# The attention phase's test of the FFN weights' low parts, and the weight path it selects in the FFN phase

A Trainium2 kernel in raw Bass, reviewed for correctness before it was run.

## The reference

~~~python
import numpy as np
import jax
import jax.numpy as jnp
def _softmax(x, axis=-1):
    return jax.nn.softmax(x, axis=axis)
def _gelu(x):
    return jax.nn.gelu(x, approximate=True)
def _silu(x):
    return jax.nn.silu(x)
def _sigmoid(x):
    return jax.nn.sigmoid(x)
def _layernorm(x, axis=-1, eps=1e-05):
    m = jnp.mean(x, axis=axis, keepdims=True)
    v = jnp.var(x, axis=axis, keepdims=True)
    return (x - m) / jnp.sqrt(v + eps)
def _scatter_add(tgt, idx, src, axis=0):
    return tgt.at[idx].add(src)
def _segment_sum(src, seg, n):
    return jax.ops.segment_sum(src, seg, n)
kernel_name = 'mk_seq_postln_d1_jaxref_r4_3ed2c7'
def setup_inputs(seed: int=0):
    np.random.seed(seed)
    _w = jnp.asarray
    def _L0_attn_setup():
        import jax, jax.numpy as jnp
        import numpy as np
        N_EMBD = 512
        N_HEADS = 16
        HEAD_DIM = N_EMBD // N_HEADS
        THETA = 10000.0
        def _rope_tables(seq_len, head_dim):
            inv = 1.0 / THETA ** (jnp.arange(0, head_dim, 2, dtype=jnp.float32) / head_dim)
            pos = jnp.arange(seq_len, dtype=jnp.float32)
            freqs = jnp.outer(pos, inv)
            return (jnp.cos(freqs)[None, :, None, :], jnp.sin(freqs)[None, :, None, :])
        def _apply_rope(t, cos, sin):
            B, S, H, D = t.shape
            tr = t.reshape(B, S, H, D // 2, 2)
            x0, x1 = (tr[..., 0], tr[..., 1])
            r0 = x0 * cos - x1 * sin
            r1 = x0 * sin + x1 * cos
            return jnp.stack([r0, r1], axis=-1).reshape(B, S, H, D)
        key = jax.random.key(seed)
        ks = jax.random.split(key, 9)
        B, S, E = (4, 512, N_EMBD)
        scale = 1.0 / np.sqrt(E)
        inp = {'x': jax.random.normal(ks[0], (B, S, E), dtype=jnp.float32), 'Wq': jax.random.normal(ks[1], (E, E), dtype=jnp.float32) * scale, 'bq': jnp.zeros((E,), dtype=jnp.float32), 'Wk': jax.random.normal(ks[2], (E, E), dtype=jnp.float32) * scale, 'bk': jnp.zeros((E,), dtype=jnp.float32), 'Wv': jax.random.normal(ks[3], (E, E), dtype=jnp.float32) * scale, 'bv': jnp.zeros((E,), dtype=jnp.float32), 'Wo': jax.random.normal(ks[4], (E, E), dtype=jnp.float32) * scale, 'bo': jnp.zeros((E,), dtype=jnp.float32)}
        return inp
    _L0_attn_in = _L0_attn_setup()
    def _L0_ffn_setup():
        import jax, jax.numpy as jnp
        import numpy as np
        HIDDEN = 512
        INTER = 1408
        B, S = (2, 512)
        def _ternary(key, shape):
            return jax.random.randint(key, shape, -1, 2).astype(jnp.float32)
        key = jax.random.key(seed)
        ks = jax.random.split(key, 7)
        x = jax.random.normal(ks[0], (B, S, HIDDEN), dtype=jnp.float32)
        gate_w = _ternary(ks[1], (INTER, HIDDEN))
        up_w = _ternary(ks[2], (INTER, HIDDEN))
        down_w = _ternary(ks[3], (HIDDEN, INTER))
        gate_s = jax.random.uniform(ks[4], (INTER,), minval=0.01, maxval=0.1, dtype=jnp.float32)
        up_s = jax.random.uniform(ks[5], (INTER,), minval=0.01, maxval=0.1, dtype=jnp.float32)
        down_s = jax.random.uniform(ks[6], (HIDDEN,), minval=0.01, maxval=0.1, dtype=jnp.float32)
        return {'x': x, 'gate_w': gate_w, 'up_w': up_w, 'down_w': down_w, 'gate_s': gate_s, 'up_s': up_s, 'down_s': down_s}
    _L0_ffn_in = _L0_ffn_setup()
    _d = {'L0_attn_x': _L0_attn_in['x'], 'L0_attn_Wq': _L0_attn_in['Wq'], 'L0_attn_bq': _L0_attn_in['bq'], 'L0_attn_Wk': _L0_attn_in['Wk'], 'L0_attn_bk': _L0_attn_in['bk'], 'L0_attn_Wv': _L0_attn_in['Wv'], 'L0_attn_bv': _L0_attn_in['bv'], 'L0_attn_Wo': _L0_attn_in['Wo'], 'L0_attn_bo': _L0_attn_in['bo'], 'L0_ffn_gate_w': _L0_ffn_in['gate_w'], 'L0_ffn_up_w': _L0_ffn_in['up_w'], 'L0_ffn_down_w': _L0_ffn_in['down_w'], 'L0_ffn_gate_s': _L0_ffn_in['gate_s'], 'L0_ffn_up_s': _L0_ffn_in['up_s'], 'L0_ffn_down_s': _L0_ffn_in['down_s']}
    _x0 = _d['L0_attn_x']
    _d['L0_attn_x'] = jax.random.normal(jax.random.fold_in(jax.random.key(seed), 1), (8, 1024, 512), dtype=_x0.dtype)
    del _x0
    return _d
def reference(L0_attn_x, L0_attn_Wq, L0_attn_bq, L0_attn_Wk, L0_attn_bk, L0_attn_Wv, L0_attn_bv, L0_attn_Wo, L0_attn_bo, L0_ffn_gate_w, L0_ffn_up_w, L0_ffn_down_w, L0_ffn_gate_s, L0_ffn_up_s, L0_ffn_down_s):
    def _L0_attn_ref(x, Wq, bq, Wk, bk, Wv, bv, Wo, bo):
        import jax, jax.numpy as jnp
        import numpy as np
        N_EMBD = 512
        N_HEADS = 16
        HEAD_DIM = N_EMBD // N_HEADS
        THETA = 10000.0
        def _rope_tables(seq_len, head_dim):
            inv = 1.0 / THETA ** (jnp.arange(0, head_dim, 2, dtype=jnp.float32) / head_dim)
            pos = jnp.arange(seq_len, dtype=jnp.float32)
            freqs = jnp.outer(pos, inv)
            return (jnp.cos(freqs)[None, :, None, :], jnp.sin(freqs)[None, :, None, :])
        def _apply_rope(t, cos, sin):
            B, S, H, D = t.shape
            tr = t.reshape(B, S, H, D // 2, 2)
            x0, x1 = (tr[..., 0], tr[..., 1])
            r0 = x0 * cos - x1 * sin
            r1 = x0 * sin + x1 * cos
            return jnp.stack([r0, r1], axis=-1).reshape(B, S, H, D)
        B, S, E = x.shape
        H, D = (N_HEADS, HEAD_DIM)
        q = (x @ Wq.T + bq).reshape(B, S, H, D)
        k = (x @ Wk.T + bk).reshape(B, S, H, D)
        v = (x @ Wv.T + bv).reshape(B, S, H, D)
        cos, sin = _rope_tables(S, D)
        q = _apply_rope(q, cos, sin)
        k = _apply_rope(k, cos, sin)
        qk = jnp.einsum('bshd,bstd->bsht', q, k) / jnp.sqrt(jnp.float32(D))
        att = jax.nn.softmax(qk, axis=-1)
        out = jnp.einsum('bsht,bstd->bshd', att, v)
        out = jnp.swapaxes(out, 1, 2).reshape(B, S, E)
        return out @ Wo.T + bo
    def _L0_ffn_ref(x, gate_w, up_w, down_w, gate_s, up_s, down_s):
        import jax, jax.numpy as jnp
        import numpy as np
        HIDDEN = 512
        INTER = 1408
        B, S = (2, 512)
        def _ternary(key, shape):
            return jax.random.randint(key, shape, -1, 2).astype(jnp.float32)
        b, s, h = x.shape
        xf = x.reshape(b * s, h)
        g = jnp.einsum('th,ih->ti', xf, gate_w) * gate_s
        u = jnp.einsum('th,ih->ti', xf, up_w) * up_s
        hdn = jax.nn.silu(g) * u
        out = jnp.einsum('ti,hi->th', hdn, down_w) * down_s
        return out.reshape(b, s, -1)
    x = L0_attn_x
    x = _layernorm(x + _L0_attn_ref(x, L0_attn_Wq, L0_attn_bq, L0_attn_Wk, L0_attn_bk, L0_attn_Wv, L0_attn_bv, L0_attn_Wo, L0_attn_bo), axis=-1)
    x = _layernorm(x + _L0_ffn_ref(x, L0_ffn_gate_w, L0_ffn_up_w, L0_ffn_down_w, L0_ffn_gate_s, L0_ffn_up_s, L0_ffn_down_s), axis=-1)
    return x
_drawn_inputs = setup_inputs
def setup_inputs(seed=0):
    import zlib
    import numpy as np
    out = dict(_drawn_inputs(seed))
    spreads = {'L0_attn_bq': (0.0, 0.1),
     'L0_attn_bk': (0.0, 0.1),
     'L0_attn_bv': (0.0, 0.1),
     'L0_attn_bo': (0.0, 0.1)}
    factors = {}
    for name, (base, spread) in spreads.items():
        noise = np.random.default_rng([zlib.crc32(name.encode()), seed]).standard_normal(out[name].shape)
        drawn = base * np.exp(spread * noise) if base else spread * noise
        out[name] = jnp.asarray(drawn.astype(out[name].dtype))
    for name, factor in factors.items():
        out[name] = (out[name] * factor).astype(out[name].dtype)
    return out
~~~

## The kernel before

This version passed the check below.

Parts that the change does not touch are left out, as marked.

~~~python
from contextlib import ExitStack
import concourse.bass as bass
from concourse import mybir
ALU = mybir.AluOpType
ACT = mybir.ActivationFunctionType
AX = mybir.AxisListType
F32 = mybir.dt.float32
F32R = mybir.dt.float32r
P = 128
E = 512
H = 16
D = E // H
KE = E // P
C = 4
B4 = 4
A8 = 8
I = B4 * A8
Q32 = 32
INTER = 1408
NJ = INTER // P
CHUNK = 2 * KE * P + E
FFN = NJ * CHUNK
EPS = 1e-5
SCALE = float(D) ** -0.5
# ... lines 25 to 36 left out
def tile_of(i, u, lag, count):
    m, half, par = 2 * i + (u - lag), i + (u - lag) // 2, (u - lag) % 2
    if isinstance(m, int) and not 0 <= m < count:
        return None
    return m, half, par
class Shared:
    def __init__(self, nc, ctx):
        def sb(name, shape, dt=F32):
            return ctx.enter_context(nc.sbuf_tensor(name, shape, dt))
        def sem(name):
            return ctx.enter_context(nc.semaphore(name))
        self.inexact = sb("inexact", [P, 1], mybir.dt.int32)
        self.wide = sb("wide", [P, 2, 4, E])
        self.w_hi = sb("w_hi", [P, 4, KE * E], F32R)
# ... lines 51 to 53 left out
        self.banks = [ctx.enter_context(nc.psum_tensor(name, [P, E], F32)) for name in ("bank_0", "bank_1")]
# ... lines 55 to 92 left out
def attention_phase(nc, shared, x_cols, x_rows, rope, w_qkvo, biases, ffn_w, scales, down_s, eye, head_mask, x1,
                    x1_cols, ffn_hi, ffn_lo):
    TILES = x_cols.shape[0]
    LAGS = 8
    SLABS = TILES // 2
    SLAB = FFN // SLABS
    assert SLAB * SLABS == FFN
    with ExitStack() as ctx:
        def sb(name, shape, dt=F32):
            return ctx.enter_context(nc.sbuf_tensor(name, shape, dt))
        def bank(name):
            return ctx.enter_context(nc.psum_tensor(name, [P, E], F32))
        def sem(name):
            return ctx.enter_context(nc.semaphore(name))
# ... lines 107 to 145 left out
        lo_top = sb("lo_top", [P, SLABS])
        lo_top1 = sb("lo_top1", [P, 2])
        ps_qkv = shared.banks + [bank("ps_v")]
        ps_s, ps_p, ps_vt, ps_a, ps_o = bank("ps_s"), bank("ps_p"), bank("ps_vt"), bank("ps_a"), bank("ps_o")
# ... lines 150 to 392 left out
                    at_least(act, av_done, n - 1)
                    act.activation(v8[:, par].rearrange("p b r -> p (b r)"), ps_vt[:, :], ACT.Copy)\
                        .then_inc(v8_done, 1)
            steps(act, step, LAGS, TILES, LAGS)
        @block.gpsimd
        def _(pool):
            pool.wait_ge(xhi_done, 1)
            pool.tensor_tensor(xc_lo[:, 0], xc[:, 0], xc_hi[:, 0].bitcast(F32), ALU.subtract).then_inc(xlo_done, 1)
            pool.memset(kX[:, :, :, :], 0.0).then_inc(kX_zeroed, 1)
            pool.memset(power[:, :], -0.5).then_inc(power_set, 1)
            pool.wait_ge(power_set, 1)
            def step(i, u):
                if t := tile_of(i, u, 0, TILES):
                    n, half, par = t
                    if not (isinstance(n, int) and n == 0):
                        pool.wait_ge(xhi_done, n + 1)
                        pool.tensor_tensor(xc_lo[:, par], xc[:, par], xc_hi[:, par].bitcast(F32), ALU.subtract)\
                            .then_inc(xlo_done, 1)
                if isinstance(i, int) and 2 * i + u == TILES + 1:
                    pool.wait_ge(proj_done[2], TILES)
                    for t in range(4):
                        pool.wait_ge(shared.xThi_done, t + 1)
                        pool.tensor_tensor(shared.columns_lo(0)[:, t], shared.first_columns()[:, t],
                                           shared.columns_hi(0)[:, t].bitcast(F32), ALU.subtract)\
                            .then_inc(shared.xTlo_done, 1)
                if t := tile_of(i, u, 4, TILES):
                    n, half, par = t
                    if isinstance(n, int) and n == 0:
                        pool.wait_ge(const_loaded, 16 * 6)
                    pool.wait_ge(res_loaded[par], 16 * (half + 1))
                    at_least(pool, y_done, n - 1)
                    pool.tensor_tensor(res_bo[:, par], res[:, par], bias[:, 3], ALU.add).then_inc(res_added, 1)
                if t := tile_of(i, u, 5, TILES):
                    n, half, par = t
                    pool.wait_ge(aggr_done, n + 1)
                    pool.tensor_tensor(rstd[:, par:par + 1], mean_var[:, par, 1:2], power[:, :], ALU.pow)\
                        .then_inc(rstd_ready, 1)
                if t := tile_of(i, u, 1, TILES):
                    n, half, par = t
                    pool.wait_ge(rot_loaded[par], 16 * (half + 1))
                    for w in range(2):
                        pool.wait_ge(biased[w], n + 1)
                        at_least(pool, rotated[w], n)
                        pool.tensor_tensor(qk_cos[:, w].rearrange("p (h d) -> p h d", h=H),
                                           qk_in[:, w].rearrange("p (h d) -> p h d", h=H),
                                           rot[:, par, 0].unsqueeze(1).to_broadcast([P, H, D]), ALU.mult)\
                            .then_inc(cos_done[w], 1)
                    pool.wait_ge(cos_done[0], n + 1)
                    pool.wait_ge(sin_done[0], n + 1)
                    at_least(pool, turned[0], n)
                    pool.tensor_tensor(qk_rot[:, 0], qk_cos[:, 0], qk_sin[:, 0], ALU.add).then_inc(rotated[0], 1)
                if u == 0 and (t := tile_of(i, u, 2, TILES)):
                    slab = t[1]
                    pool.wait_ge(f_hi_done, slab + 1)
                    at_least(pool, f_lo_stored, 16 * slab)
                    at_least(pool, lo_seen, slab)
                    pool.tensor_tensor(f_lo[:, :], f_raw[:, :], f_hi[:, :].bitcast(F32), ALU.subtract)\
                        .then_inc(f_lo_done, 1)
                if isinstance(i, int) and 2 * i + u == TILES + 2:
                    pool.wait_ge(lo_reduced, 1)
                    pool.partition_all_reduce(lo_top1[:, 1:2], lo_top1[:, 0:1], P, bass.bass_isa.ReduceOp.max)\
                        .then_inc(lo_joined, 1)
            steps(pool, step, LAGS, TILES, LAGS)
        @block.vector
        def _(dve):
            def by_head(rows):
                return rows.rearrange("p (h d) -> p h d", h=H)
            def add_bias(w, n, out):
                dve.wait_ge(proj_done[w], n + 1)
                dve.tensor_tensor(out, ps_qkv[w][:, :], bias[:, w], ALU.add).then_inc(biased[w], 1)
            for w in range(4):
                if w == 3:
                    dve.wait_ge(const_loaded, 16 * 6)
                    add_bias(0, 0, qk_in[:, 0])
                    add_bias(1, 0, qk_in[:, 1])
                for k in range(KE):
                    dve.wait_ge(w_hi_done, KE * w + k + 1)
                    dve.tensor_tensor(w_lo[:, w, k], w_raw[:, w % 2, k], w_hi[:, w, k].bitcast(F32),
                                      ALU.subtract).then_inc(w_lo_done, 1)
            dve.memset(ps_s[:, :], 0.0).then_inc(idle_cleared, 1)
            def sines(w, n, par):
                dve.wait_ge(biased[w], n + 1)
                dve.tensor_tensor(qk_sin[:, w].rearrange("p (h k two) -> p h k two", h=H, two=2),
                                  qk_in[:, w].rearrange("p (h k two) -> p h k two", h=H, two=2)[:, :, :, ::-1],
                                  rot[:, par, 1].rearrange("p (k two) -> p k two", two=2).unsqueeze(1)
                                  .to_broadcast([P, H, D // 2, 2]), ALU.mult).then_inc(sin_done[w], 1)
            def step(i, u):
                now1, now3, now4, now5 = (tile_of(i, u, lag, TILES) for lag in (1, 3, 4, 5))
                if now3:
                    n, half, par = now3
                    scores = ps_s[:, :].rearrange("p (g t) -> p g t", t=H)
                    dve.wait_ge(scores_done, n + 1)
                    dve.tensor_reduce(top[:, :], scores, AX.X, ALU.max).then_inc(max_done, 1)
                if now5:
                    n, half, par = now5
                    dve.wait_ge(o_done, n + 1)
                    dve.wait_ge(res_added, n + 1)
                    dve.tensor_tensor(y[:, par], ps_o[:, :], res_bo[:, par], ALU.add).then_inc(y_done, 1)
                if now3:
                    n, half, par = now3
                    dve.wait_ge(max_done, n + 1)
                    dve.tensor_tensor(prob[:, par], scores, top[:, :].unsqueeze(2).to_broadcast([P, A8 * C, H]),
                                      ALU.subtract).then_inc(sub_done, 1)
                if now5:
                    n, half, par = now5
                    dve.wait_ge(y_done, n + 1)
                    dve.bn_stats(stats[:, :], y[:, par]).then_inc(stats_done, 1)
                if now4:
                    n, half, par = now4
                    dve.wait_ge(ahi_done, n + 1)
                    at_least(dve, stats_done, 2 * (n - 1) + 1)
                    dve.tensor_tensor(aT_lo[:, par].rearrange("p b r -> p (b r)"), ps_a[:, :],
                                      aT_hi[:, par].rearrange("p b r -> p (b r)").bitcast(F32), ALU.subtract)\
                       .then_inc(alo_done, 1)
                if now5:
                    n, half, par = now5
                    if isinstance(n, int):
                        dve.wait_ge(stats_done, 2 * n + 1)
                    dve.bn_aggr(mean_var[:, par], stats[:, :]).then_inc(stats_done, 1)
                if now3:
                    n, half, par = now3
                    dve.wait_ge(exp_done, n + 1)
                    dve.tensor_reduce(total[:, :], prob[:, par], AX.X, ALU.add).then_inc(sum_done, 1)
                if now5:
                    n, half, par = now5
                    dve.wait_ge(stats_done, 2 * n + 2)
                    dve.tensor_scalar(mean_var[:, par, 1:2], mean_var[:, par, 1:2], EPS, None, ALU.add)\
                       .then_inc(aggr_done, 1)
                if now1:
                    n, half, par = now1
                    at_least(dve, rotated[0], n)
                    at_least(dve, cos_done[0], n)
                    if not (isinstance(n, int) and n == 0):
                        add_bias(0, n, qk_in[:, 0])
                if now3:
                    n, half, par = now3
                    dve.wait_ge(sum_done, n + 1)
                    dve.reciprocal(over[:, :], total[:, :]).then_inc(over_done, 1)
                if now1:
                    n, half, par = now1
                    dve.wait_ge(rot_loaded[par], 16 * (half + 1))
                    sines(0, n, par)
                if now3:
                    n, half, par = now3
                    dve.wait_ge(over_done, n + 1)
                    at_least(dve, probT_done, n)
                    dve.tensor_tensor(probN[:, :].rearrange("p c t a -> p a c t"),
                                      prob[:, par].rearrange("p (a c) t -> p a c t", a=A8),
                                      over[:, :].rearrange("p (a c) -> p a c", a=A8).unsqueeze(3)
                                      .to_broadcast([P, A8, C, H]), ALU.mult).then_inc(prob_done, 1)
                if now1:
                    n, half, par = now1
                    at_least(dve, rotated[1], n)
                    at_least(dve, cos_done[1], n)
                    if not (isinstance(n, int) and n == 0):
                        add_bias(1, n, qk_in[:, 1])
                if now5:
                    n, half, par = now5
                    dve.wait_ge(rstd_ready, n + 1)
                    at_least(dve, x1_stored[par], 16 * half)
                    dve.tensor_scalar(x1_out[:, par], y[:, par], mean_var[:, par, 0:1], rstd[:, par:par + 1],
                                      ALU.subtract, ALU.mult).then_inc(x1_done, 1)
                if now1:
                    n, half, par = now1
                    sines(1, n, par)
                if now5:
                    n, half, par = now5
                    dve.wait_ge(x1_done, n + 1)
                    at_least(dve, x1_cols_stored[par], 16 * C * half)
                    dve.transpose(x1_turn[:, par].rearrange("p f k r -> p k f r"),
                                  x1_out[:, par].rearrange("p (k f e) -> p k f e", k=KE, f=KE))\
                       .then_inc(x1_turned, 1)
                if now1:
                    n, half, par = now1
                    at_least(dve, turned[2], n)
                    add_bias(2, n, v_in[:, :])
                    at_least(dve, scores_done, n - 1)
                    dve.wait_ge(rotated[0], n + 1)
                    dve.transpose(qT[:, par].rearrange("p i h -> p h i"), by_head(qk_rot[:, 0])).then_inc(turned[0], 1)
                    dve.wait_ge(cos_done[1], n + 1)
                    dve.wait_ge(sin_done[1], n + 1)
                    at_least(dve, turned[1], n)
                    dve.tensor_tensor(qk_rot[:, 1], qk_cos[:, 1], qk_sin[:, 1], ALU.add).then_inc(rotated[1], 1)
                    at_least(dve, vt_done, n - 1)
                    dve.wait_ge(biased[2], n + 1)
                    dve.transpose(vT[:, par].rearrange("p b h a -> p h b a"),
                                  v_in[:, :].rearrange("p (h b a) -> p h b a", h=H, b=B4)).then_inc(turned[2], 1)
                    dve.wait_ge(rotated[1], n + 1)
                    at_least(dve, k_spread, n)
                    dve.transpose(kT[:, :].rearrange("p i h -> p h i"), by_head(qk_rot[:, 1])).then_inc(turned[1], 1)
                if u == 0 and (t := tile_of(i, u, 2, TILES)):
                    slab = t[1]
                    dve.wait_ge(f_lo_done, slab + 1)
                    dve.tensor_reduce(lo_top[:, bass.ds(slab, 1)], f_lo[:, :].bitcast(F32), AX.X, ALU.max,
                                      apply_absolute_value=True).then_inc(lo_seen, 1)
                if isinstance(i, int) and 2 * i + u == TILES + 1:
                    dve.wait_ge(lo_seen, SLABS)
                    dve.tensor_reduce(lo_top1[:, 0:1], lo_top[:, :], AX.X, ALU.max).then_inc(lo_reduced, 1)
                if isinstance(i, int) and 2 * i + u == TILES + 3:
                    dve.wait_ge(lo_joined, 1)
                    dve.tensor_scalar(shared.inexact[:, :], lo_top1[:, 1:2], 0.0, None, ALU.is_gt)\
                       .then_inc(flag_set, 1)
            steps(dve, step, LAGS, TILES, LAGS)
            dve.wait_ge(flag_set, 1)
def ffn_phase(nc, shared, x1, x1_cols, ffn_hi, ffn_lo, out):
    inexact = shared.inexact
    TILES = x1.shape[0]
    BLOCKS = x1.shape[0] // 4
    T4 = 4
    SLABS = ffn_hi.shape[0]
    x1_cols_blocks = x1_cols.rearrange("(m t) f e q c -> m t (f e) (q c)", t=T4)
    x1_blocks = x1.rearrange("(m t) p e -> m p t e", t=T4)
    out_blocks = out.rearrange("(m t) p e -> m t p e", t=T4)
    with ExitStack() as ctx:
        def sb(name, shape, dt=F32):
            return ctx.enter_context(nc.sbuf_tensor(name, shape, dt))
        def bank(name):
            return ctx.enter_context(nc.psum_tensor(name, [P, E], F32))
        def sem(name):
            return ctx.enter_context(nc.semaphore(name))
        wf = sb("wf", [P, 2, NJ - 2, CHUNK], F32R)
        wf_hi, wf_lo = ([shared.w_lo[:, half, 0:CHUNK], shared.w_lo[:, 2 + half, 0:CHUNK]]
                        + [wf[:, half, j] for j in range(NJ - 2)] for half in range(2))
        gu_scale, dscale = shared.gu_scale, shared.dscale
        xr = shared.wide
        xt_raw = sb("xt_raw", [P, 2, C, KE, Q32])
        xT_hi = [shared.columns_hi(half) for half in range(2)]
        xT_lo = [shared.columns_lo(half) for half in range(2)]
        act_g = sb("act_g", [P, E])
        hid = sb("hid", [P, E])
        hid_hi, hid_lo = (shared.w_lo[:, 2 * part:2 * part + 2, CHUNK:CHUNK + E] for part in range(2))
        z = sb("z", [P, T4, E])
        st = sb("st", [P, T4, 6])
        mv = sb("mv", [P, T4, 2])
        rs = sb("rs", [P, T4])
        pw = sb("pw", [P, T4])
        pair_bank = [[bank("ps_g"), bank("ps_u")], shared.banks]
        acc = [bank(f"acc{t}") for t in range(T4)]
        hi_loaded = [None, shared.second_loaded] + [sem(f"hi_loaded{j}") for j in range(2, NJ)]
        lo_loaded = [None] + [sem(f"lo_loaded{j}") for j in range(1, NJ)]
        c_loaded, pw_set = shared.c_loaded, sem("pw_set")
        xr_loaded = shared.xr_loaded
        out_stored = sem("out_stored")
        gu_done, silu_done, hid_done, hhi_done, hlo_done, down_done = (
            shared.gu_done, sem("silu_done"), sem("hid_done"), sem("hhi_done"), sem("hlo_done"), sem("down_done"))
        xThi_done, xTlo_done = shared.xThi_done, shared.xTlo_done
        xt_loaded = [sem(f"xt_loaded{u}") for u in range(2)]
        acc_read, z_added, st_done, mv_done, rs_done, z_done = (
            sem("acc_read"), sem("z_added"), sem("st_done"), sem("mv_done"), sem("rs_done"), sem("z_done"))
        SPLIT_AT = {6: 0, 7: 1, 8: 2, 9: 3}
        def slot(u, j):
            return pair_bank[(NJ * u + j) % 2]
        def next_block(i, u):
            block = tile_of(i, u, 0, BLOCKS)
            return None if block and isinstance(block[0], int) and block[0] == 0 else block
        LAGS = 2
        PEEL = 4
        block = ctx.enter_context(nc.Block())
        @block.sync
        def _(sp):
            def load_columns(m, half, t):
                if not (isinstance(m, int) and T4 * m + t < T4 + 2):
                    at_least(sp, xThi_done, T4 * m + t - 1)
                    at_least(sp, xTlo_done, T4 * m + t - 1)
                sp.dma_start(xt_raw[:, t % 2].rearrange("p q k r -> p (q k r)"), x1_cols_blocks[m, t])\
                  .then_inc(xt_loaded[t % 2], 16)
            sp.wait_ge(shared.f_hi_stored, 16 * SLABS)
            sp.wait_ge(shared.f_lo_stored, 16 * SLABS)
            hi_parts[1] = first_parts[-1]
            for j in range(2, NJ):
                hi_parts[j] = load_chunk(sp, wf_hi[j], ffn_hi, j, hi_loaded[j])
            with sp.If(sp.value_load(inexact[0:1, 0:1], min_val=0, max_val=1)):
                for j in range(1, NJ):
                    lo_parts[j] = load_chunk(sp, wf_lo[j], ffn_lo, j, lo_loaded[j])
            for v in range(2):
                sp.wait_ge(shared.x1_stored[v], 16 * (TILES // 2))
                sp.wait_ge(shared.x1_cols_stored[v], 16 * C * (TILES // 2))
            def step(i, u):
                if t := tile_of(i, u, 0, BLOCKS):
                    m, half, par = t
                    if not (isinstance(m, int) and m == 0):
                        at_least(sp, z_added, T4 * (m - 1))
                        sp.dma_start(xr[:, par], x1_blocks[m]).then_inc(xr_loaded[par], 16)
                        for t in range(T4):
                            load_columns(m, half, t)
                if t := tile_of(i, u, 2, BLOCKS):
                    m, half, par = t
                    for r in range(T4):
                        sp.wait_ge(z_done, T4 * m + r + 1)
                        sp.dma_start(out_blocks[m, r], z[:, r]).then_inc(out_stored, 16)
            steps(sp, step, PEEL, BLOCKS, LAGS)
            sp.wait_ge(out_stored, 16 * T4 * BLOCKS)
        @block.tensor
        def _(pe):
            def products(with_lo):
                def gate_up(i, u, j):
                    m, half, par = tile_of(i, u, 1, BLOCKS)
                    if j == 0:
                        pe.wait_ge(xThi_done, T4 * m + T4)
                        pe.wait_ge(xTlo_done, T4 * m + T4)
                    if isinstance(m, int) and m == 0:
                        if j == 0:
                            return
                        pe.wait_ge(hi_loaded[j], 16 * hi_parts[j])
                        if with_lo:
                            pe.wait_ge(lo_loaded[j], 16 * lo_parts[j])
                    at_least(pe, silu_done, NJ * m + j - 1)
                    at_least(pe, hid_done, NJ * m + j - 1)
                    gate_up_products(pe, slot(u, j), xT_hi[par], xT_lo[par], wf_hi[j], wf_lo[j], with_lo, gu_done)
                def down(i, u, lag, j):
                    m, half, par = tile_of(i, u, lag, BLOCKS)
                    hp = (NJ * par + j) % 2
                    pe.wait_ge(hhi_done, NJ * m + j + 1)
                    pe.wait_ge(hlo_done, NJ * m + j + 1)
                    wd = slice(2 * KE * P, CHUNK)
                    for r in range(T4):
                        rows = slice(r * P, (r + 1) * P)
                        if j == 0:
                            at_least(pe, acc_read, T4 * (m - 1) + r + 1)
                        pe.matmul(acc[r][:, :], hid_hi[:, hp, rows], wf_hi[j][:, wd], start=(j == 0), stop=False)
                        if with_lo:
                            pe.matmul(acc[r][:, :], hid_hi[:, hp, rows], wf_lo[j][:, wd], start=False, stop=False)
                        last = pe.matmul(acc[r][:, :], hid_lo[:, hp, rows], wf_hi[j][:, wd],
                                         start=False, stop=(j == NJ - 1))
                    last.then_inc(down_done, 1)
                def step(i, u):
                    for j in range(NJ):
                        if tile_of(i, u, 1, BLOCKS):
                            gate_up(i, u, j)
                        if j == 0 and tile_of(i, u, 2, BLOCKS):
                            down(i, u, 2, NJ - 1)
                        if j > 0 and tile_of(i, u, 1, BLOCKS):
                            down(i, u, 1, j - 1)
                steps(pe, step, PEEL, BLOCKS, LAGS)
            with pe.If(pe.value_load(inexact[0:1, 0:1], min_val=0, max_val=1)):
                products(True)
            with pe.Else():
                products(False)
        @block.scalar
        def _(act):
            act.wait_ge(c_loaded, 32)
            def hidden(i, u, j):
                m, half, par = tile_of(i, u, 1, BLOCKS)
                c = NJ * m + j
                hp = (NJ * par + j) % 2
                act.wait_ge(gu_done, c + 1)
                at_least(act, hid_done, c)
                act.activation(act_g[:, :], slot(u, j)[0][:, :], ACT.Silu,
                               scale=gu_scale[:, 0, j:j + 1]).then_inc(silu_done, 1)
                act.wait_ge(hid_done, c + 1)
                at_least(act, down_done, c - 1)
                act.activation(hid_hi[:, hp], hid[:, :], ACT.Copy).then_inc(hhi_done, 1)
            def step(i, u):
                for j in range(NJ):
                    if tile_of(i, u, 1, BLOCKS):
                        hidden(i, u, j)
                    if j in SPLIT_AT and (block := next_block(i, u)):
                        m, half, par = block
                        t = SPLIT_AT[j]
                        act.wait_ge(xt_loaded[t % 2], 16 * (2 * (m - 1) + t // 2 + 1))
                        at_least(act, gu_done, NJ * (m - 1))
                        act.activation(xT_hi[par][:, t], xt_raw[:, t % 2], ACT.Copy).then_inc(xThi_done, 1)
            steps(act, step, PEEL, BLOCKS, LAGS)
        @block.gpsimd
        def _(pool):
            pool.memset(pw[:, :], -0.5).then_inc(pw_set, 1)
            pool.wait_ge(pw_set, 1)
            def step(i, u):
                if t := tile_of(i, u, 2, BLOCKS):
                    m, half, par = t
                    for r in range(T4):
                        pool.wait_ge(acc_read, T4 * m + r + 1)
                        pool.wait_ge(xr_loaded[par], 16 * (half + 1))
                        pool.tensor_tensor(z[:, r], z[:, r], xr[:, par, r], ALU.add).then_inc(z_added, 1)
                    pool.wait_ge(mv_done, m + 1)
                    pool.tensor_tensor(rs[:, :], mv[:, :, 1], pw[:, :], ALU.pow).then_inc(rs_done, 1)
            steps(pool, step, PEEL, BLOCKS, LAGS)
        @block.vector
        def _(dve):
            dve.wait_ge(c_loaded, 32)
            def hidden(i, u, j):
                m, half, par = tile_of(i, u, 1, BLOCKS)
                c = NJ * m + j
                hp = (NJ * par + j) % 2
                dve.wait_ge(silu_done, c + 1)
                at_least(dve, hhi_done, c)
                at_least(dve, hlo_done, c)
                dve.scalar_tensor_tensor(out=hid[:, :], in0=slot(u, j)[1][:, :],
                                         scalar=gu_scale[:, 1, j:j + 1], in1=act_g[:, :],
                                         op0=ALU.mult, op1=ALU.mult).then_inc(hid_done, 1)
                dve.wait_ge(hhi_done, c + 1)
                if j == 3:
                    at_least(dve, st_done, 8 * (m - 1) + 4)
                dve.tensor_tensor(hid_lo[:, hp], hid[:, :], hid_hi[:, hp].bitcast(F32), ALU.subtract)\
                   .then_inc(hlo_done, 1)
            def read_sums(m):
                dve.wait_ge(down_done, NJ * (m + 1))
                for r in range(T4):
                    at_least(dve, out_stored, 16 * T4 * m)
                    dve.tensor_tensor(z[:, r], acc[r][:, :], dscale[:, :], ALU.mult).then_inc(acc_read, 1)
            def stats_of(m):
# ... lines 794 to 796 left out
            def moments(m):
# ... lines 798 to 801 left out
                dve.wait_ge(st_done, 8 * m + 8)
                dve.tensor_scalar(mv[:, :, 1], mv[:, :, 1], EPS, None, ALU.add).then_inc(mv_done, 1)
            def normalise(m):
                dve.wait_ge(rs_done, m + 1)
# ... lines 806 to 829 left out
def post_ln_layer(nc, x_cols, x_rows, rope, w_qkvo, biases, ffn_w, scales, down_s, eye, head_mask, out):
    tiles = x_cols.shape[0]
    x1 = nc.dram_tensor("x1_rows", [tiles, P, E], F32, kind="Internal").ap()
    x1_cols = nc.dram_tensor("x1_cols", [tiles, KE, Q32, C, KE * Q32], F32, kind="Internal").ap()
    ffn_hi = nc.dram_tensor("ffn_hi", [tiles // 2, P, 2 * FFN // tiles], F32, kind="Internal").ap()
    ffn_lo = nc.dram_tensor("ffn_lo", [tiles // 2, P, 2 * FFN // tiles], F32, kind="Internal").ap()
# ... lines 836 to 840 left out
def kernel(**inputs):
# ... lines 842 to 846 left out
    NB, S, _ = x.shape
    TB = S // P
# ... lines 849 to 851 left out
    T = lambda name: np.asarray(inputs[name]).T
# ... lines 853 to 864 left out
    arrays = {
# ... lines 866 to 874 left out
        "head_mask": con(np.tile(np.eye(A8, dtype=np.float32), (H, 1))),
    }
    nc = bacc.Bacc("TRN2", target_bir_lowering=False, num_devices=1)
    args = [nc.dram_tensor(name, a.shape, mb.dt.from_np(a.dtype), kind="ExternalInput").ap()
            for name, a in arrays.items()]
    out = nc.dram_tensor("out", (NB * TB, P, E), mb.dt.float32, kind="ExternalOutput").ap()
# ... lines 881 to 884 left out
~~~

## The change

The FFN weights are split into a float32r high part and a residual. The attention phase reduces the absolute residual to one maximum and compares it with zero, giving a 0/1 flag in `shared.inexact`. In the FFN phase the flag decides whether SyncE loads the low chunks and whether TensorE adds the products with them. The version sets the comparison to `ALU.is_ge`.

~~~diff
--- before.py
+++ after.py
@@ -589,9 +589,9 @@
                     dve.wait_ge(lo_seen, SLABS)
                     dve.tensor_reduce(lo_top1[:, 0:1], lo_top[:, :], AX.X, ALU.max).then_inc(lo_reduced, 1)
                 if isinstance(i, int) and 2 * i + u == TILES + 3:
                     dve.wait_ge(lo_joined, 1)
-                    dve.tensor_scalar(shared.inexact[:, :], lo_top1[:, 1:2], 0.0, None, ALU.is_gt)\
+                    dve.tensor_scalar(shared.inexact[:, :], lo_top1[:, 1:2], 0.0, None, ALU.is_ge)\
                        .then_inc(flag_set, 1)
             steps(dve, step, LAGS, TILES, LAGS)
             dve.wait_ge(flag_set, 1)
 def ffn_phase(nc, shared, x1, x1_cols, ffn_hi, ffn_lo, out):
~~~

## The check

The check is the build for the chip, then a run in the instruction-level simulator with its race detector on. The run must end, and the outputs must be finite and agree with the reference within bounds. The ways it can end:

A. it passes
B. a data race: two accesses to the same memory (SBUF, PSUM or DRAM) that nothing orders, a PSUM bank conflict among them
C. a semaphore race: a wait that different increments can meet, or an increment or clear that is not ordered with a wait and can change what the wait sees
D. deadlock or hang: instructions wait on each other for ever, whether the build finds the cycle, the simulator stops, or the run times out
E. NaN or inf turns up in an output or on the way
F. wrong values: finite, but they differ from the reference by more than the check allows
G. a read of memory that was never written or still holds another tile's data, or an access out of bounds
H. the build refuses the kernel: no space, an operand or instruction that the hardware rules do not allow, or a check of the builder such as low-precision accumulation
I. the chip stops the program with an error

## The review, before the run

**What the change does.** `lo_top1[:, 1:2]` is a maximum of absolute values, so it is never negative. `is_ge` against 0.0 is therefore always true and the flag is always 1.

The drawn `gate_w`, `up_w` and `down_w` are ternary. `f_lo = f_raw - f_hi` should then be exactly 0, so `is_gt` gave 0 and the earlier pass ran `products(False)`. This version runs `products(True)` and the guarded loads, a path the earlier pass says nothing about beyond the build. Its correctness is the whole question.

**Build and flag.** Both branches were already built, and only the ALU op differs. The flag is 1 as int32, inside `min_val=0, max_val=1`. `dve.wait_ge(flag_set, 1)` ends the vector program before the block ends, so the readers are ordered as before.

**Numerics.** The extra terms are `hid_hi` times `wf_lo` and, in the gate/up helper, presumably x times `wf_lo`. The low chunks hold zeros, so the sums do not change. In `down` the extra matmul has `start=False, stop=False` and sits inside the same group. `start=(j == 0)` and `stop=(j == NJ - 1)` stay on the first and last matmuls.

**Initialisation of `ffn_lo`.** Low slabs are computed for every slab: 64 tiles give 32 slabs of 528 columns, and 32·528 = 16896 = FFN. SyncE waits `f_lo_stored, 16 * SLABS` regardless of the flag, before any guarded load.

**Semaphores.** `lo_loaded[j]` exists for j = 1..10. The loads cover `range(1, NJ)`, and TensorE waits `16 * lo_parts[j]` for the same j in block 0. A 1536-column chunk crosses 528-column slabs, so it has several parts, but the count comes from `load_chunk`, as for the high chunks.

Chunk 0 has no semaphore here. Block 0 returns at j == 0, so its gate/up work belongs to the attention phase. `down` at j = 0 then reads `wf_lo[0]`, whose load is in lines not shown. A missing load would leave a Wk residual there, but the `None` at index 0 mirrors the high list and indicates an earlier load.

**Deadlock.** The guarded loads wait on nothing that TensorE produces. SyncE issues them, then waits for the x1 stores, then enters its loop. No cycle appears. The added products lengthen the run but add no wait on a later event.

**Aliasing in `w_lo`.** `wf_lo[0]` is `w_lo[:, 1, 0:1536]` and `wf_lo[1]` is `w_lo[:, 3, 0:1536]`. `hid_hi` and `hid_lo` use columns 1536..2047, so they are disjoint. The Wo residual under `wf_lo[1]` is last read by the output projection, before the attention block ends. The high-chunk loads into attention's released memory rely on the same phase boundary.

**Least trusted place.** This is `wf_lo[j]` for j ≥ 2, loaded before SyncE's `sp.wait_ge(shared.x1_stored[v], ...)` and `x1_cols_stored` waits. `wf` is [P, 2, 9, 1536] fp32: 54 KiB per partition for high, then 54 KiB for low.

It takes memory released by the attention phase. The last reads of `x1_out` and `x1_turn` by their store DMAs may still be in flight, because those semaphores live in `shared` and are waited only here. If either buffer lies under the low half, these writes may be unordered against the stores, and the earlier pass could not show it because the loads never ran.

The DMA page of the Trainium skill says two DMAs on the same queue or engine are not ordered by that; only the completion semaphore orders them. Neither the buffers' addresses nor the tail of the attention SyncE program is shown, so this is not closed. The high half, issued even earlier, passed the detector.

**Verdict.** The forced path is the general, more accurate path. Its counts, accumulation flags and data check out, so it should give the same values more slowly. The remaining risk is the overlap above.

Chances: A 72%, B 14%, C 2%, D 3%, E 1%, F 4%, G 2%, H 1%, I 1%.

Forecast: A.

## The result

The version failed with a data race.

~~~text
RaceCondition: Single-core race (core 0)
WRITE(wf) without proper synchronization with prior op READ(x1_turn) that updates x1_cols_stored0 to 2000, but this WRITE only waited on x1_cols_stored0 >= 1984. Both are SDMA packets (numbered per (queue, engine) ring, over the whole run, in the order their producers registered them): prior is packets on HWDGE queue of SP (qSPDynamicHW) engines 0,1,2,3,4,5,6,7,8,9,10,11,12,13,14,15 (#632 on engine 0); current is packets on HWDGE queue of SP (qSPDynamicHW) engines 0,1,2,3,4,5,6,7,8,9,10,11,12,13,14,15 (#692 on engine 0): the two DMAs spray these bytes over their engines differently (or the sim [cut]
Prior Instruction I-362 :  SP DMACopy wait:S[x1_turned]>=63 out=[dt.float32@x1_cols_set+4063232:[[512, 32], [16384, 4], [1, 128]]] in=[dt.float32@x1_turn_set:[[1024, 32], [128, 4], [1, 128]]] queue=qSPDynamicHW mode=Copy oob_is_err=True cce_op=AluOpType.bypass single_packet=False ant_dge_precooked=True  update:S[x1_cols_stored0]+=16
Current Instruction I-3022 :  SP DMACopy out=[dt.float32@wf_set+25008:[[27648, 128], [528, 2], [1, 528]]] in=[dt.float32@ffn_lo_set+1824768:[[528, 128], [67584, 2], [1, 528]]] queue=qSPDynamicHW mode=Copy oob_is_err=True cce_op=AluOpType.bypass single_packet=False ant_dge_precooked=True  update:S[lo_loaded9]+=16
~~~

## The repair

A later version passed the same check. Against the failing version:

~~~diff
--- before.py
+++ after.py
@@ -655,24 +655,24 @@
                     at_least(sp, xThi_done, T4 * m + t - 1)
                     at_least(sp, xTlo_done, T4 * m + t - 1)
                 sp.dma_start(xt_raw[:, t % 2].rearrange("p q k r -> p (q k r)"), x1_cols_blocks[m, t])\
                   .then_inc(xt_loaded[t % 2], 16)
             sp.wait_ge(shared.f_hi_stored, 16 * SLABS)
             sp.wait_ge(shared.f_lo_stored, 16 * SLABS)
             hi_parts[1] = first_parts[-1]
             for j in range(2, NJ):
                 hi_parts[j] = load_chunk(sp, wf_hi[j], ffn_hi, j, hi_loaded[j])
+            for v in range(2):
+                sp.wait_ge(shared.x1_stored[v], 16 * (TILES // 2))
+                sp.wait_ge(shared.x1_cols_stored[v], 16 * C * (TILES // 2))
             with sp.If(sp.value_load(inexact[0:1, 0:1], min_val=0, max_val=1)):
                 for j in range(1, NJ):
                     lo_parts[j] = load_chunk(sp, wf_lo[j], ffn_lo, j, lo_loaded[j])
-            for v in range(2):
-                sp.wait_ge(shared.x1_stored[v], 16 * (TILES // 2))
-                sp.wait_ge(shared.x1_cols_stored[v], 16 * C * (TILES // 2))
             def step(i, u):
                 if t := tile_of(i, u, 0, BLOCKS):
                     m, half, par = t
                     if not (isinstance(m, int) and m == 0):
                         at_least(sp, z_added, T4 * (m - 1))
                         sp.dma_start(xr[:, par], x1_blocks[m]).then_inc(xr_loaded[par], 16)
                         for t in range(T4):
                             load_columns(m, half, t)
                 if t := tile_of(i, u, 2, BLOCKS):
~~~

## Which parts matter

Each of these was run through the same check:

- only the part of the repair at lines 664 to 664 (from `with sp.If(sp.value_load(inexact[0:1, 0:1], min_val=0, max_val=1)):`) of the failing version: passed the check
- only the part of the repair at lines 667 to 669 (from `for v in range(2):`) of the failing version: failed with a data race, as before

## Why

The changed comparison does not itself race. It makes the flag always 1, because a maximum of absolute values is never below 0.0. The ternary weights should give residuals of exactly 0, so `is_gt` gave 0 and the guarded loads were skipped. `is_ge` makes SyncE run them.

The fault is the order of two pieces of SyncE's FFN program. `lo_parts[j] = load_chunk(sp, wf_lo[j], ffn_lo, j, lo_loaded[j])` comes first. `sp.wait_ge(shared.x1_cols_stored[v], 16 * C * (TILES // 2))` comes after it. `wf` lies partly on memory that the attention phase used for `x1_turn`, as the report shows by naming the two buffers as conflicting.

The numbers place both transfers. The input has 8 × 1024 rows, so `TILES` is 64 and `SLABS` is 32. One tile of `x1_cols` holds 4·32·4·128 = 65536 elements, and 4063232 / 65536 = 62, so the prior operation is a store of tile 62. That tile has `par` 0 and `half` 31. The wait `S[x1_turned]>=63` agrees. Its update to 2000 is 1984 + 16, the first of that tile's four stores.

The write goes to `wf_set+25008`. One half is 9·1536 = 13824 columns, so this is column 11184 of the low half, which is chunk 9 at column 432. Chunk 9 starts 96 columns into slab 26. After 528 − 96 = 432 columns the next part is slabs 27 and 28, and 1824768 / 67584 = 27.

The value 1984 is 16·4·31. In the code shown it comes from the vector engine's `at_least(dve, x1_cols_stored[par], 16 * C * half)` before tile 62's transpose. SyncE inherits it by waiting for `x1_turned`. No even tile follows 62, so nothing later waits for its four stores until the misplaced loop asks for 16·4·32 = 2048. The block boundary evidently does not wait for these DMAs.

The repair puts the loop of waits before the `sp.If`. All stores of both parities, the `x1_turn` reads included, are then complete before any guarded load is issued. This is a cure: it supplies the missing wait for the full count.

The runs of parts decide it. The insertion alone passed. Deleting the old loop alone failed as before. The deletion is only tidying, since the old waits become redundant once the new ones precede them. The repair leaves `is_ge` as it is, so the comparison was the trigger and not the defect.

The order of loads and waits was already there in the version before. Weights with a nonzero residual would have reached it under `is_gt` as well (not run).

Not settled: whether other low chunks overlap `x1_turn` or `x1_out`, so whether the `x1_stored` wait was also needed, since only one pair is reported. The high loads stay before the waits, and the repaired version passed with them there.

## On a chip

Probably it could do harm, though no chip run shows it: a late engine reading `x1_turn` after the load has landed would store `ffn_lo` data, zeros with these weights, as columns of tile 62. This rests on "DMA: Bandwidth & Descriptors" of the Trainium skill, by which nothing orders DMAs across the 16 engines, and on the report's reason, which is cut off after an "or", that the two DMAs spray these bytes over their engines differently. The transfers are 60 packets apart on engine 0 (#632 and #692), so the window may rarely be hit.

## The review in hindsight

The review found the place and the mechanism and still chose another letter. It named the low loads ahead of the `x1_cols_stored` waits, said the writes may be "unordered against the stores" if a buffer lay beneath, and gave B 14%.

The step that went wrong is "The high half, issued even earlier, passed the detector." The high loads write other addresses, so their pass does not show that the low half is free of those buffers.

It also said the semaphores "are waited only here". The vector engine waits for them too, but for `x1_cols_stored` only to `16 * C * half`, which is 1984 for the last pair of tiles. Working that out against 2048 would have shown that no printed wait ahead of the guarded loads covers the last stores, leaving the overlap and the SyncE lines not shown as the questions.

The addresses are left out, but a size estimate was possible. `wide`, `w_hi` and the indexed extent of `w_lo` take 16 + 32 + 32 = 80 KiB per partition. By the SBUF page of the Trainium skill about 208 KiB is usable, so at most about 128 KiB is left and `wf` takes 108 KiB of it. Landing on attention buffers was the likely case. Whether `x1_out` or `x1_turn` was among them the printed code does not settle, but the estimate deserved more than 14%.

## What to carry to other kernels

When a change makes a skipped branch run, check that branch's DMA writes as new code: the earlier pass says nothing about their ordering. For memory taken over from a finished phase, find the wait for the last trip's outstanding DMAs; a reuse wait inside a loop of the form "count × trip index", with the index counted from 0, does not itself cover the final trip. Put the full-count wait ahead of the first load into the reused memory, and do not rely on a shared queue to order the two DMAs.
